# A change to a kernel

A Trainium2 kernel in Tile for eight cores. Each change is traced through the code before it is run; then its result is given, and at the end why.

## The inputs

From the reference program:

~~~python
kernel_name = 'mk_decoder_preln_d1_seqx_r2_f0b5b6'
~~~

The reference program's inputs, by name, type and shape, before any split over the cores:

~~~text
x: bfloat16 [2, 2048, 512]
ctx_1024: bfloat16 [2, 77, 512]
L0_attn_W_q: bfloat16 [512, 512]
L0_attn_W_k: bfloat16 [512, 512]
L0_attn_W_v: bfloat16 [512, 512]
L0_attn_W_o: bfloat16 [512, 512]
L0_ffn_weights: bfloat16 [512, 512]
L0_ffn_scale: bfloat16 [512]
L0_ffn_bias: bfloat16 [512]
~~~

## The kernel

This version passes the check below.

~~~python
import ml_dtypes
import numpy as np
import concourse.bass as bass
from concourse import mybir
B, S, D, H, DK, FC = 2, 2048, 512, 16, 32, 77
EPS = 1e-5
GELU_A = 0.044715
GELU_C = 1.5957691216057308
RC = 4.25
NPT = 18
NQ = 256
XCH = ((0, 0, 512), (1, 0, 512), (2, 0, 512), (3, 0, 256), (3, 256, 256))
OWNER = {0: (0, 0), 1: (0, 256), 2: (1, 0), 3: (1, 256), 4: (2, 0), 5: (2, 256), 6: (3, 0), 7: (4, 0)}
LAST = len(XCH) - 1
BLOCKS = [(0, (0, 1)), (1, (0, 1)), (0, (2,)), (1, (2,)), (0, (3,)), (1, (3,)), (2, (0, 1, 2, 3)), (3, (0, 1, 2, 3))]
BLOCKS += [(c, (4, 5)) for c in range(4)] + [(c, (6, 7)) for c in range(4)] + [(c, tuple(range(8))) for c in range(4, 8)]
def input_shard_spec():
    heads = (("core_b", "hbm"), None)
    return {
        "x": ("core_a", None, None),
        "ctx_1024": ("core_a", None, None),
        "L0_attn_W_q": heads,
        "L0_attn_W_k": heads,
        "L0_attn_W_v": heads,
    }
def _tables():
    inv = 1.0 / 10000.0 ** (np.arange(0, DK, 2, dtype=np.float32) / DK)
    ang = np.arange(S, dtype=np.float32)[None, :] * inv[:, None].astype(np.float32)
    cos = np.repeat(np.cos(ang), 2, axis=0)
    sin = np.repeat(np.sin(ang), 2, axis=0)
    sin[0::2] *= -1.0
    t = np.stack([np.tile(cos, (4, 1)), np.tile(sin, (4, 1))], axis=1)
    t = t.reshape(128, 2, 4, 512).transpose(2, 0, 1, 3)
    return np.ascontiguousarray(t).astype(np.float16)
class Clock:
    LAT = 0.2
    def __init__(self):
        self.t = {"pe": 0.0, "act": 0.0, "dve": 0.0, "pool": 0.0}
        self.mode = None
    def op(self, eng, cost, ready=0.0):
        start = max(self.t[eng], ready + self.LAT)
        self.t[eng] = start + cost
        return self.t[eng]
    def pe(self, cols, mode, ready=0.0):
        start = max(self.t["pe"] + (0.11 if mode != self.mode else 0.0), ready + self.LAT)
        self.mode = mode
        self.t["pe"] = start + cols / 1950.0
        return self.t["pe"]
def kernel(tc, ins, outs):
    nc = tc.nc
    bf, f32, f16, i32 = mybir.dt.bfloat16, mybir.dt.float32, mybir.dt.float16, mybir.dt.int32
    AF, ALU, ET = mybir.ActivationFunctionType, mybir.AluOpType, mybir.EngineType
    x, ctx = ins["x"], ins["ctx_1024"]
    out = outs[0]
    group = [list(range(8))]
    ck = Clock()
    rope_d = nc.inline_tensor(_tables(), name="rope_tables")
    cst = np.zeros((128, 256), np.float32)
    cst[:, :128] = np.eye(128)
    cst[np.arange(128), 128 + (np.arange(128) ^ 1)] = 1.0
    cst_d = nc.inline_tensor(cst.astype(ml_dtypes.bfloat16), name="const_mats")
    pid_pe = nc.tensor.partition_id()
    pid_sp = nc.sync.partition_id()
    slot0 = nc.tensor.snap((pid_pe // 4) * 4)
    tok0 = nc.sync.snap((pid_sp % 4) * 128)
    tok0s = nc.sync.snap((pid_sp % 4) * 64)
    with (
        tc.manual_schedule(engines={ET.PE, ET.Activation, ET.DVE, ET.Pool, ET.SP}),
        tc.sbuf_pool(name="const", bufs=1) as cp,
        tc.sbuf_pool(name="xin", bufs=2) as xp,
        tc.sbuf_pool(name="work", bufs=2) as wp,
        tc.sbuf_pool(name="once", bufs=1) as w1,
        tc.sbuf_pool(name="big", bufs=4) as bp,
        tc.sbuf_pool(name="od", bufs=4) as odp,
        tc.sbuf_pool(name="pt", bufs=NPT // 2) as pp,
        tc.psum_pool(name="ops", bufs=1) as ops,
        tc.psum_pool(name="mps", bufs=2) as mps,
    ):
        sps_pool = tc.psum_pool(name="sps", bufs=1)
        sps = sps_pool.__enter__()
        V_, A_, G_, T_ = nc.vector, nc.scalar, nc.gpsimd, nc.tensor
        xg = [bp.tile([128, 4, 512], bf, name="xg") for grp in range(4)]
        rope = [cp.tile([128, 2, 512], f16, name=f"rope{grp}") for grp in range(4)]
        cmat = cp.tile([128, 256], bf, name="cmat")
        ident, pswap = cmat[:, 0:128], cmat[:, 128:256]
        wraw = {nm: cp.tile([128, 512], bf, name=f"w{nm}") for nm in ("q", "k", "v")}
        A_.preload_act_table_set("natural_log_exp_and_others")
        def load_w(nm):
            nc.sync.dma_start(out=wraw[nm][:], in_=ins[f"L0_attn_W_{nm}"][:, :])
        for n in range(4):
            nc.sync.dma_start(out=xg[0][:, n, :], in_=x[0, n * 128 : (n + 1) * 128, :])
            if n == 0:
                nc.sync.dma_start(out=cmat[:], in_=cst_d[:, :])
        load_w("q")
        load_w("k")
        nc.sync.dma_start(out=rope[0][:], in_=rope_d[0])
        load_w("v")
        for grp in range(1, 4):
            nc.sync.dma_start(
                out=xg[grp][:],
                in_=x[0, grp * 512 : (grp + 1) * 512, :].rearrange("(n p) d -> p n d", p=128),
            )
            nc.sync.dma_start(out=rope[grp][:], in_=rope_d[grp])
        wo_raw = cp.tile([128, 4, 512], bf, name="wo_raw")
        nc.sync.dma_start(out=wo_raw[:], in_=ins["L0_attn_W_o"][:, :].rearrange("(n p) d -> p n d", p=128))
        wf_raw = cp.tile([128, 4, 512], bf, name="wf_raw")
        nc.sync.dma_start(out=wf_raw[:], in_=ins["L0_ffn_weights"][:, :].rearrange("(n p) d -> p n d", p=128))
        ctx_sb = cp.tile([FC, 512], bf, name="ctx_sb")
        nc.sync.dma_start(out=ctx_sb[:], in_=ctx[0, :, :])
        fscale = cp.tile([128, 4], bf, name="fscale")
        with nc.allow_non_contiguous_dma("small per-row scale"):
            nc.sync.dma_start(out=fscale[:], in_=ins["L0_ffn_scale"][:].rearrange("(n p) -> p n", p=128))
        biasb = cp.tile([128, 512], bf, name="biasb")
        nc.sync.dma_start(out=biasb[:], in_=ins["L0_ffn_bias"][:].unsqueeze(0).to_broadcast([128, 512]))
        xown = []
        for j, (grp, qo, nq) in enumerate(XCH):
            n = nq // 4
            t = cp.tile([n, 512], bf, name=f"xown{j}")
            off = tok0 if n == 128 else tok0s
            nc.sync.dma_start(out=t[:], in_=x[0, bass.ds(off + grp * 512 + qo, n), :])
            xown.append(t)
        dummy = cp.tile([128, 512], bf, name="dummy")
        V_.memset(dummy[:], 0.5)
        epsc = cp.tile([128, 1], f32, name="epsc")
        V_.memset(epsc[:], EPS)
        ones = cp.tile([128, 32], bf, name="ones")
        V_.memset(ones[:], 1.0)
        neghalf = cp.tile([128, 4], f32, name="neghalf")
        G_.memset(neghalf[:], -0.5)
        wtile = ops.tile([128, 2, NQ], f32, name="O")
        def warm(n):
            for _ in range(n):
                T_.matmul(wtile[:].rearrange("p a b -> p (a b)"), dummy[:, 0:128], dummy[:], start=True, stop=True)
        warm(8)
        xT = [cp.tile([128, 4, 512], bf, name=f"xT{grp}") for grp in range(4)]
        KT = [cp.tile([128, 512], bf, name=f"K{g}") for g in range(4)]
        QT = [cp.tile([128, 512], bf, name=f"Q{g}") for g in range(4)]
        V = [cp.tile([128, 4, 128], bf, name=f"V{grp}") for grp in range(4)]
        mv = [cp.tile([128, 4, 2], f32, name=f"mv{grp}") for grp in range(4)]
        nb = [cp.tile([128, 4], f32, name=f"nb{grp}") for grp in range(4)]
        rs = [cp.tile([128, 4], f32, name=f"rs{grp}") for grp in range(4)]
        def stats(grp, lo, hi):
            st = wp.tile([128, 2, 6], f32, name="st")
            for n in range(lo, hi):
                V_.bn_stats(st[:, n - lo, :], xg[grp][:, n, :])
            for n in range(lo, hi):
                V_.bn_aggr(mv[grp][:, n, :], st[:, n - lo, :])
        wT = {}
        def score_tile(three):
            return sps.tile([128, 3, 512], f32, name="s3") if three else sps.tile([128, 2, 512], f32, name="s2")
        def wtrans(nm):
            ps = score_tile(nm == "q")
            v = ps[:, 0:2, :].rearrange("p a b -> p (a b)").rearrange("p (d n) -> p d n", n=256)
            for dt in range(4):
                T_.matmul(v[:, dt, :], wraw[nm][:, dt * 128 : (dt + 1) * 128], cmat[:], start=True, stop=True)
            wT[nm] = cp.tile([128, 4, 256], bf, name=f"wT{nm}")
            return v, wT[nm]
        def ln_exp(grp, lo, hi):
            lv = wp.tile([128, 4], f32, name="lv")
            A_.activation(lv[:, lo:hi], mv[grp][:, lo:hi, 1], AF.Ln, bias=epsc[:, 0:1])
            A_.activation(rs[grp][:, lo:hi], lv[:, lo:hi], AF.Exp, scale=-0.5)
        xh = {}
        st23 = cp.tile([128, 2, 6], f32, name="st23")
        def normalise_x(eng, grp, n):
            t = wp.tile([128, 512], bf, name=f"xh{n % 2}")
            if eng is V_:
                V_.tensor_scalar(t[:], xg[grp][:, n, :], mv[grp][:, n, 0:1], rs[grp][:, n : n + 1], ALU.subtract, ALU.mult)
            else:
                G_.tensor_scalar(t[:], xg[grp][:, n, :], rs[grp][:, n : n + 1], nb[grp][:, n : n + 1], ALU.mult, ALU.add)
            xh[grp, n] = t
        def neg_mean_rstd(grp, lo, hi):
            G_.tensor_tensor(out=nb[grp][:, lo:hi], in0=mv[grp][:, lo:hi, 0], in1=rs[grp][:, lo:hi], op=ALU.mult)
            G_.tensor_scalar(nb[grp][:, lo:hi], nb[grp][:, lo:hi], -1.0, 0.0, ALU.mult, ALU.add)
        def group_rstd(grp, lo, hi):
            ve = wp.tile([128, 4], f32, name="ve")
            G_.tensor_scalar(ve[:, lo:hi], mv[grp][:, lo:hi, 1], 1.0, EPS, ALU.mult, ALU.add)
            G_.tensor_tensor(out=rs[grp][:, lo:hi], in0=ve[:, lo:hi], in1=neghalf[:, lo:hi], op=ALU.pow)
            neg_mean_rstd(grp, lo, hi)
        def rope_add(grp, t, dst, sl):
            r = wp.tile([128, 2, 256], bf, name="tt")
            V_.tensor_tensor(out=r[:], in0=t, in1=rope[grp][:, :, sl], op=ALU.mult)
            V_.tensor_tensor(out=dst[:, sl], in0=r[:, 0, :], in1=r[:, 1, :], op=ALU.add)
        def project(nm, t, grp, sl):
            for half in range(2):
                for dt in range(4):
                    T_.matmul(t[:, half, :], wT[nm][:, dt, half * 128 : half * 128 + 128], xT[grp][:, dt, sl], start=dt == 0, stop=dt == 3)
        def bank(t, i):
            return t[:, i, :].rearrange("p (a b) -> p a b", a=2)
        ha, hb = slice(0, 256), slice(256, 512)
        stats(0, 0, 2)
        ln_exp(0, 0, 2)
        psq, tq = wtrans("q")
        V_.bn_stats(st23[:, 0, :], xg[0][:, 2, :])
        normalise_x(V_, 0, 0)
        normalise_x(V_, 0, 1)
        A_.activation(tq[:], psq, AF.Copy)
        x01 = mps.tile([128, 2, 4, 128], bf, name="m")
        for n in range(2):
            for dt in range(4):
                T_.transpose(x01[:, n, dt, :], xh[0, n][:, dt * 128 : (dt + 1) * 128], ident)
        psk, tk = wtrans("k")
        A_.activation(tk[:], psk, AF.Copy)
        warm(3)
        V_.bn_stats(st23[:, 1, :], xg[0][:, 3, :])
        for n in range(2):
            V_.bn_aggr(mv[0][:, 2 + n, :], st23[:, n, :])
        group_rstd(0, 2, 4)
        for n in range(2):
            V_.tensor_copy(xT[0][:, :, n * 128 : (n + 1) * 128], x01[:, n, :, :])
        t2 = score_tile(True)
        t3 = score_tile(False)
        project("q", bank(t2, 0), 0, ha)
        normalise_x(V_, 0, 2)
        normalise_x(V_, 0, 3)
        rope_add(0, bank(t2, 0), QT[0], ha)
        project("k", bank(t3, 0), 0, ha)
        x23 = mps.tile([128, 2, 4, 128], bf, name="m")
        for n in range(2):
            for dt in range(4):
                T_.transpose(x23[:, n, dt, :], xh[0, 2 + n][:, dt * 128 : (dt + 1) * 128], ident)
        A_.activation(xT[0][:, :, 256:512].rearrange("p d (n t) -> p n d t", n=2), x23[:], AF.Copy)
        rope_add(0, bank(t3, 0), KT[0], ha)
        stats(1, 0, 2)
        group_rstd(1, 0, 2)
        ck.t.update(pe=0.0, act=0.0, dve=1.5, pool=1.5)
        k_ready = [0.0] + [1e9] * 7
        q_ready = [0.0] + [1e9] * 7
        v_ready = [1e9] * 8
        s_ready = [0.0, 0.0, 2.5] + [1e9] * 5
        psum = {"free": 0.0, "last": 0.0}
        def released(e):
            psum["free"], psum["last"] = psum["last"], e
            return e
        def evac(cost, e):
            return released(ck.op("dve", cost, e))
        def rotary_q(grp):
            p1 = mps.tile([128, 512], f32, name="m")
            for dt in range(4):
                if dt == 2:
                    yield 0.0, 1024, "hold"
                T_.matmul(p1[:], wT["q"][:, dt, 0:128], xT[grp][:, dt, :], start=dt == 0, stop=dt == 3)
                e = ck.pe(512, "f")
            ps = wp.tile([128, 512], bf, name="p1s")
            V_.tensor_copy(ps[:], p1[:])
            e = evac(0.65, e)
            t1 = wp.tile([128, 512], bf, name="t1")
            V_.tensor_tensor(out=t1[:], in0=ps[:], in1=rope[grp][:, 0, :], op=ALU.mult)
            ck.op("dve", 0.4)
            yield e, 512
            p2 = mps.tile([128, 512], f32, name="m")
            T_.matmul(p2[:], pswap, ps[:], start=True, stop=True)
            e = ck.pe(512, "f", e)
            t2 = wp.tile([128, 512], bf, name="t2")
            V_.tensor_tensor(out=t2[:], in0=p2[:], in1=rope[grp][:, 1, :], op=ALU.mult)
            e = evac(0.65, e)
            V_.tensor_tensor(out=QT[grp][:], in0=t1[:], in1=t2[:], op=ALU.add)
            e = ck.op("dve", 0.45)
            q_ready[2 * grp] = q_ready[2 * grp + 1] = e
        def v_half(hg):
            grp, o = hg // 2, 2 * (hg % 2)
            yield 0.0, 512
            ps = mps.tile([128, 2, 128], f32, name="m")
            for n in range(2):
                if n:
                    yield 0.0, 512, "hold"
                for dt in range(4):
                    T_.matmul(ps[:, n, :], xT[grp][:, dt, (o + n) * 128 : (o + n + 1) * 128], wT["v"][:, dt, :], start=dt == 0, stop=dt == 3)
                e = ck.pe(512, "f")
            V_.tensor_copy(V[grp][:, o : o + 2, :], ps[:])
            v_ready[hg] = evac(0.4, e)
        def rstd_of(hg):
            grp, o = hg // 2, 2 * (hg % 2)
            stats(grp, o, o + 2)
            group_rstd(grp, o, o + 2)
            s_ready[hg] = ck.op("pool", 1.3, ck.op("dve", 1.4))
        def normalised(hg, eng):
            grp, o = hg // 2, 2 * (hg % 2)
            for n in range(o, o + 2):
                normalise_x(eng, grp, n)
                e = ck.op("dve", 0.35, s_ready[hg]) if eng is V_ else ck.op("pool", 0.75, s_ready[hg])
            return e
        def turned(hg, e):
            grp, o = hg // 2, 2 * (hg % 2)
            yield e, 512
            ps = mps.tile([128, 4, 256], bf, name="m")
            for n in range(2):
                if n:
                    yield e, 512, "hold"
                for dt in range(4):
                    T_.transpose(ps[:, dt, n * 128 : (n + 1) * 128], xh[grp, o + n][:, dt * 128 : (dt + 1) * 128], ident)
                e2 = ck.pe(512, "f", e)
            V_.tensor_copy(xT[grp][:, :, o * 128 : o * 128 + 256], ps[:])
            x_ready[hg] = evac(0.65, e2)
        def rotated(nm, hg, pool):
            grp, o = hg // 2, 2 * (hg % 2)
            sl = slice(o * 128, o * 128 + 256)
            dst = KT[grp] if nm == "k" else QT[grp]
            if pool is mps:
                yield x_ready[hg], 1024
            else:
                yield x_ready[hg], 1024, "hold"
            pk = pool.tile([128, 2, 256], f32, name="m" if pool is mps else "O")
            for half in range(2):
                if half:
                    yield 0.0, 1024, "hold"
                for dt in range(4):
                    T_.matmul(pk[:, half, :], wT[nm][:, dt, half * 128 : half * 128 + 128], xT[grp][:, dt, sl], start=dt == 0, stop=dt == 3)
                e = ck.pe(1024, "f", x_ready[hg])
            rope_add(grp, pk[:], dst, sl)
            e = ck.op("dve", 0.65, e)
            if pool is mps:
                released(e)
            (k_ready if nm == "k" else q_ready)[hg] = ck.op("dve", 0.3)
        def keys(hg):
            yield from rotated("k", hg, mps)
        x_ready = [0.0] * 8
        def first_task():
            yield 0.3, 1024
            pk = mps.tile([128, 2, 256], f32, name="m")
            project("k", pk, 0, hb)
            e = ck.pe(2048, "f")
            rope_add(0, pk[:], KT[0], hb)
            evac(0.65, e)
            k_ready[1] = ck.op("dve", 0.3, e)
            e2 = normalised(2, G_)
            yield 0.3, 1024, "hold"
            pq = ops.tile([128, 2, NQ], f32, name="O")
            project("q", pq, 0, hb)
            e = ck.pe(2048, "f")
            rope_add(0, pq[:], QT[0], hb)
            q_ready[1] = ck.op("dve", 0.95, e)
            rstd_of(3)
            yield from turned(2, e2)
            n3 = normalised(3, G_)
            yield from rotated("k", 2, ops)
            yield from turned(3, n3)
            yield from rotated("k", 3, ops)
            rstd_of(4)
            yield from rotated("q", 2, mps)
            n4 = normalised(4, G_)
            yield from rotated("q", 3, ops)
            yield 0.0, 512
            ps = mps.tile([128, 4, 128], bf, name="m")
            for dt in range(4):
                T_.transpose(ps[:, dt, :], wraw["v"][:, dt * 128 : (dt + 1) * 128], ident)
            wT["v"] = cp.tile([128, 4, 128], bf, name="wTv")
            V_.tensor_copy(wT["v"][:], ps[:])
            e = evac(0.4, ck.pe(512, "f"))
            rstd_of(5)
            yield e, 0
            yield from v_half(0)
            yield from v_half(1)
            yield from turned(4, n4)
            n5 = normalised(5, G_)
            yield from v_half(2)
            yield from keys(4)
            rstd_of(6)
            yield from v_half(3)
            yield from turned(5, n5)
            n6 = normalised(6, G_)
            yield from v_half(4)
            yield from keys(5)
            rstd_of(7)
            yield from turned(6, n6)
            n7 = normalised(7, G_)
            yield from v_half(5)
            yield from keys(6)
            yield from turned(7, n7)
            yield from v_half(6)
            yield from keys(7)
            yield from v_half(7)
        def q_task(grp):
            yield 0.0, 1024
            yield from rotary_q(grp)
        late = {}
        def evac_t(dst, src, cols):
            V_.tensor_copy(dst, src)
            return evac(0.065 + cols * 0.52 / 1000, ck.t["pe"])
        def wo_task():
            woT = bp.tile([128, 4, 512], bf, name="xg")
            for g in range(4):
                yield 0.0, 512
                ps = mps.tile([128, 4, 128], bf, name="m")
                for m in range(4):
                    T_.transpose(ps[:, m, :], wo_raw[:, m, g * 128 : (g + 1) * 128], ident)
                ck.pe(512, "f")
                evac_t(woT[:, g, :], ps[:].rearrange("p a b -> p (a b)"), 512)
            late["woT"] = woT
        def wf_task():
            sg = bp.tile([128, 4, 512], bf, name="xg")
            sm = cp.tile([128, 4], f32, name="sgm")
            sst = cp.tile([128, 4, 6], f32, name="sst")
            smv = cp.tile([128, 4, 2], f32, name="smv")
            fs = cp.tile([128, 4], f32, name="fs32")
            V_.tensor_copy(fs[:], fscale[:])
            for n in range(4):
                G_.tensor_scalar(sg[:, n, :], wf_raw[:, n, :], 0.0, 2.0, ALU.is_ge, ALU.mult)
                e = ck.op("pool", 2.1)
            yield e, 0
            for n in range(4):
                V_.bn_stats(sst[:, n, :], sg[:, n, :])
                ck.op("dve", 0.65)
                yield ck.t["pe"] + 0.6, 0
            for n in range(4):
                V_.bn_aggr(smv[:, n, :], sst[:, n, :])
            V_.tensor_copy(sm[:], smv[:, :, 0])
            for n in range(4):
                V_.tensor_scalar(sg[:, n, :], sg[:, n, :], sm[:, n : n + 1], fs[:, n : n + 1], ALU.subtract, ALU.mult)
                e = ck.op("dve", 0.33)
                if n % 2:
                    yield ck.t["pe"] + 0.6, 0
            wfT = bp.tile([128, 4, 512], bf, name="xg")
            for dt in range(4):
                yield e, 512
                ps = mps.tile([128, 4, 128], bf, name="m")
                for n in range(4):
                    T_.transpose(ps[:, n, :], sg[:, n, dt * 128 : (dt + 1) * 128], ident)
                ck.pe(512, "f")
                evac_t(wfT[:, dt, :], ps[:].rearrange("p a b -> p (a b)"), 512)
            late["wfT"] = wfT
        def ctx_task():
            cm = cp.tile([FC, 1], f32, name="cm")
            cc = w1.tile([FC, 512], bf, name="cc")
            V_.tensor_reduce(out=cm[:], in_=ctx_sb[:], axis=mybir.AxisListType.X, op=ALU.add)
            V_.tensor_scalar(cm[:], cm[:], 1.0 / 512.0, None, ALU.mult)
            V_.tensor_scalar(cc[:], ctx_sb[:], cm[:, 0:1], None, ALU.subtract)
            yield ck.op("dve", 1.2), 512
            cT = cp.tile([128, 4, FC], bf, name="cT")
            ps = mps.tile([128, 4, 128], bf, name="m")
            for dt in range(4):
                T_.transpose(ps[:, dt, 0:FC], cc[:, dt * 128 : (dt + 1) * 128], ident[0:FC, 0:FC])
            ck.pe(512, "f")
            evac_t(cT[:], ps[:, :, 0:FC], 4 * FC)
            late["cT"] = cT
        fin = {}
        def tmp(shape, dt, final, name):
            return (fin["pool"] if final else mps).tile(shape, dt, name=name if final else "m")
        def row_rstd(src, n):
            st = wp.tile([128, 6], f32, name="lst")
            V_.bn_stats(st[:n], src)
            m = wp.tile([128, 2], f32, name="lmv")
            V_.bn_aggr(m[:n], st[:n])
            e = ck.op("dve", 0.75)
            r = wp.tile([128, 1], f32, name="lrs")
            ve = wp.tile([128, 1], f32, name="lve")
            G_.tensor_scalar(ve[:n], m[:n, 1:2], 1.0, EPS, ALU.mult, ALU.add)
            G_.tensor_tensor(out=r[:n], in0=ve[:n], in1=neghalf[:n, 0:1], op=ALU.pow)
            return r, ck.op("pool", 0.9, e)
        def transposed(src, n, final):
            ps = tmp([128, 4, 128], bf, final, "fxt")
            for dt in range(4):
                T_.transpose(ps[:, dt, :n], src[:n, dt * 128 : (dt + 1) * 128], ident[:n, :n])
            e = ck.pe(512, "f")
            xt = wp.tile([128, 4, 128], bf, name="lxt")
            if final:
                A_.activation(xt[:, :, :n], ps[:, :, :n], AF.Copy)
            else:
                V_.tensor_copy(xt[:, :, :n], ps[:, :, :n])
                e = evac(0.4, e)
            return xt, e
        def tail(j, rcv, ready, final):
            grp, qo, nq = XCH[j]
            n = nq // 4
            if not final:
                yield ready, 1024
            wo = tmp([128, 512], f32, final, "fwo")
            if final:
                T_.matmul(wo[:n], ident[:n, :n], xown[j][:], start=True, stop=False)
            for g in range(4):
                if g == 2 and not final:
                    yield 0.0, 1024, "hold"
                T_.matmul(wo[:n], rcv[:, bass.ds(slot0 + g, 1), :], late["woT"][:, g, :], start=g == 0 and not final, stop=g == 3)
                e = ck.pe(512, "f", ready)
            x1 = wp.tile([128, 512], bf, name="x1")
            if final:
                A_.activation(x1[:n], wo[:n], AF.Copy)
                r, er = row_rstd(wo[:n], n)
            else:
                V_.tensor_tensor(out=x1[:n], in0=wo[:n], in1=xown[j][:], op=ALU.add)
                e = evac(0.65, e)
                r, er = row_rstd(x1[:n], n)
            yield e, 512
            xt, e = transposed(x1, n, final)
            yield e, 400
            hp = tmp([128, FC], f32, final, "fsm")
            for dt in range(4):
                T_.matmul(hp[:n], xt[:, dt, :n], late["cT"][:, dt, :], start=dt == 0, stop=dt == 3)
            e = ck.pe(400, "f", e)
            g = wp.tile([128, FC], bf, name="g")
            if final or fin.get("gelu"):
                A_.activation(g[:n], hp[:n], AF.Gelu_apprx_tanh, scale=r[:n, 0:1])
                e = max(e, er) + 0.5
                released(e)
            else:
                h = wp.tile([128, FC], f32, name="h")
                V_.tensor_scalar(h[:n], hp[:n], r[:n, 0:1], None, ALU.mult)
                evac(0.15, max(e, er))
                u = wp.tile([128, FC], f32, name="u")
                V_.tensor_tensor(out=u[:n], in0=h[:n], in1=h[:n], op=ALU.mult)
                V_.scalar_tensor_tensor(out=u[:n], in0=u[:n], scalar=1.0 / GELU_A, in1=h[:n], op0=ALU.add, op1=ALU.mult)
                e = ck.op("dve", 0.5)
                while ck.t["act"] < e and not state.get("drain"):
                    yield max(e - 2.5, ck.t["pe"] + 0.15), 0
                A_.activation(u[:n], u[:n], AF.Exp, scale=-GELU_C * GELU_A)
                e = ck.op("act", 0.15, e)
                V_.tensor_scalar(u[:n], u[:n], 1.0, None, ALU.add)
                V_.reciprocal(u[:n], u[:n])
                V_.tensor_tensor(out=g[:n], in0=u[:n], in1=h[:n], op=ALU.mult)
                e = ck.op("dve", 1.0, e)
            if final:
                op = tmp([128, 512], f32, final, "fop")
                T_.matmul(op[:n], ident[:n, :n], x1[:n], start=True, stop=False)
            yield e, 128
            gp = tmp([128, 128], bf, final, "fsm")
            T_.transpose(gp[:FC, :n], g[:n], ident[:n, :n])
            gT = wp.tile([128, 128], bf, name="gT")
            V_.tensor_copy(gT[:FC, :n], gp[:FC, :n])
            e = evac(0.15, ck.pe(128, "f", e))
            yield e, 512
            if not final:
                op = tmp([128, 512], f32, final, "fop")
            T_.matmul(op[:n], gT[:FC, :n], ctx_sb[:], start=not final, stop=True)
            e = ck.pe(512, "f", e)
            x2 = wp.tile([128, 512], bf, name="x2")
            if final:
                A_.activation(x2[:n], op[:n], AF.Copy)
                r, er = row_rstd(op[:n], n)
            else:
                V_.tensor_tensor(out=x2[:n], in0=op[:n], in1=x1[:n], op=ALU.add)
                e = evac(0.65, e)
                r, er = row_rstd(x2[:n], n)
            yield e, 512
            xt, e = transposed(x2, n, final)
            while "wfT" not in late:
                yield ck.t["pe"] + 0.5, 0
            yield e, 1024
            yp = tmp([128, 512], f32, final, "fwo")
            for dt in range(4):
                if dt == 2:
                    yield 0.0, 1024, "hold"
                T_.matmul(yp[:n], xt[:, dt, :n], late["wfT"][:, dt, :], start=dt == 0, stop=dt == 3)
                e = ck.pe(512, "f", e)
            y = wp.tile([128, 512], bf, name="y")
            V_.scalar_tensor_tensor(out=y[:n], in0=yp[:n], scalar=r[:n, 0:1], in1=biasb[:n], op0=ALU.mult, op1=ALU.add)
            evac(0.65, max(e, er))
            V_.tensor_scalar(y[:n], y[:n], 100.0, -100.0, ALU.min, ALU.max)
            yo = xp.tile([n, 512], bf, name=f"yo{n}")
            V_.tensor_tensor(out=yo[:], in0=x2[:n], in1=y[:n], op=ALU.add)
            ck.op("dve", 0.6)
            ev = (xp if n == 64 else w1).tile([n, 8, 512], bf, name=f"ev{n}")
            with tc.collective(replica_groups=group, shared_outs=[ev[:]], sems=1) as cc:
                cc.remote_dma_broadcast_einops(ev[:], yo[:], remote_sem=cc.sems[0], repeat="R p f -> S p R f")
                cc.wait_inc(cc.sems[0], 16, acquire=[ev[:]])
            t0 = grp * 512 + qo
            for b in range(2):
                nc.sync.dma_start(out=out[b, t0 : t0 + nq, :].rearrange("(r p) f -> p r f", p=n), in_=ev[:, 4 * b : 4 * b + 4, :])
        def warm_tail(k):
            if "warm" not in fin:
                fin["warm"] = fin["pool"].tile([128, 512], f32, name="fwarm")
            for _ in range(k):
                T_.matmul(fin["warm"][:], dummy[:, 0:128], dummy[:], start=True, stop=True)
        def pool_reciprocal(o, e):
            z = odp.tile([128, NQ], f32, name="rz")
            t = w1.tile([128, NQ], f32, name="rt")
            V_.tensor_scalar(z[:].bitcast(i32), o.bitcast(i32), 0x7FFFFFFF, None, ALU.bitwise_xor)
            e = ck.op("dve", 0.33, e)
            mul = lambda a, b, c: G_.tensor_tensor(out=a, in0=b, in1=c, op=ALU.mult)
            mul(t[:], o, z[:])
            G_.tensor_scalar(t[:], t[:], 1.0, -2.0 * RC, ALU.mult, ALU.add)
            mul(z[:], z[:], t[:])
            mul(t[:], o, z[:])
            G_.tensor_scalar(t[:], t[:], 1.0, 2.0 * RC * RC, ALU.mult, ALU.add)
            mul(z[:], z[:], t[:])
            return z, ck.op("pool", 3.5, e)
        snd = {}
        def normalise(c, o, e):
            X, off = OWNER[c]
            n = XCH[X][2] // 4
            if X not in snd:
                snd[X] = xp.tile([128, 8, n], bf, name=f"snd{n}")
            dst = [snd[X][:, lo + off // n : lo + (off + NQ) // n, :].rearrange("p a b -> p (a b)") for lo in (0, 4)]
            if c < 5:
                w, e = pool_reciprocal(o[:, 1, :], e)
                G_.tensor_tensor(out=w[:], in0=o[:, 0, :], in1=w[:], op=ALU.mult)
                for d in dst:
                    G_.tensor_scalar(d, w[:], -1.0 / RC**4, 0.0, ALU.mult, ALU.add)
                e = ck.op("pool", 1.5, e)
            else:
                r = w1.tile([128, NQ], f32, name="rcp")
                if X < LAST:
                    V_.reciprocal(r[:], o[:, 1, :])
                    e = ck.op("dve", 1.7, e)
                else:
                    lr = w1.tile([128, NQ], f32, name="lr")
                    A_.activation(lr[:], o[:, 1, :], AF.Ln)
                    A_.activation(r[:], lr[:], AF.Exp, scale=-1.0)
                    A_.preload_act_table_set("gelu_apprx_tanh_and_others")
                    fin["gelu"] = True
                V_.tensor_tensor(out=dst[0], in0=o[:, 0, :], in1=r[:], op=ALU.mult)
                V_.tensor_copy(dst[1], dst[0])
                e = ck.op("dve", 0.55, e)
            return e
        def exchange(X, e):
            n = XCH[X][2] // 4
            rcv = xp.tile([128, 8, n], bf, name=f"rcv{n}")
            with tc.collective(replica_groups=group, shared_outs=[rcv[:]], sems=1) as cc:
                cc.remote_dma_broadcast_einops(rcv[:], snd[X][:], remote_sem=cc.sems[0], rearrange="R p S f -> S p R f")
                cc.wait_inc(cc.sems[0], 16, acquire=[rcv[:]])
            tasks.append(tail(X, rcv, e + 2.5, X == LAST))
        tasks = [first_task(), q_task(2), wo_task(), ctx_task(), wf_task(), q_task(3)]
        Ptile, exp_end = {}, {}
        avq = []
        state = {"O": None, "o_free": 0.0, "width": 1}
        od, begun = {}, set()
        left = {X: sum(len(k) for c, k in BLOCKS if OWNER[c][0] == X) for X in range(len(XCH))}
        parts = {c: sum(1 for d, _ in BLOCKS if d == c) for c, _ in BLOCKS}
        active = []
        def heads():
            while len(active) < state["width"] and tasks:
                advance([tasks.pop(0), None], new=True)
            held = [a for a in active if len(a[1]) > 2]
            return held or active
        def advance(a, new=False):
            try:
                a[1] = next(a[0])
                if new:
                    active.append(a)
            except StopIteration:
                if not new:
                    active.remove(a)
        def ready_at(a):
            w = a[1]
            return w[0] if len(w) > 2 or w[1] == 0 else max(w[0], psum["free"])
        def av_ready(c, kp, first, last):
            e = max(exp_end[c, kp], v_ready[kp])
            return max(e, state["o_free"]) if first else e
        def emit_av():
            c, kp, first, last = avq.pop(0)
            e = av_ready(c, kp, first, last)
            X, off = OWNER[c]
            if first:
                state["O"] = ops.tile([128, 2, NQ], f32, name="O")
            O = state["O"]
            kg = kp // 2
            for which in range(2):
                for f in range(2):
                    kn = 2 * (kp % 2) + f
                    for h in range(4):
                        lhsT = V[kg][:, kn, 32 * h : 32 * h + 32] if which == 0 else ones[:]
                        T_.matmul(
                            O[32 * h : 32 * h + 32, which, :], lhsT, Ptile[c, kp, h][:, f, :],
                            start=first and f == 0 and which == 0, stop=last and f == 1, tile_position=(0, 32 * h), skip_group_check=True,
                        )
                    e2 = ck.pe(NQ, "c", e)
            if not last:
                left[X] -= 1
                return
            left[X] -= 1
            if X == LAST:
                exchange(X, normalise(c, O, e2))
                return
            if c not in od:
                od[c] = odp.tile([128, 2, NQ], f32, name="od")
            if c in begun:
                V_.tensor_tensor(out=od[c][:], in0=O[:], in1=od[c][:], op=ALU.add)
            else:
                V_.tensor_copy(od[c][:], O[:])
            begun.add(c)
            state["o_free"] = e2 = ck.op("dve", 0.65, e2)
            parts[c] -= 1
            if parts[c] == 0:
                e2 = normalise(c, od[c], e2)
            if left[X] == 0:
                exchange(X, e2)
        def fill(limit, AVMAX):
            kind = None
            while True:
                now = ck.t["pe"]
                if now >= limit:
                    return
                hs = heads()
                slack = SLACK
                fit = [a for a in hs if ready_at(a) + ck.LAT <= now + 0.05 and now + a[1][1] / 1950.0 + 0.1 <= limit + slack]
                av_ok = avq and av_ready(*avq[0]) + ck.LAT <= now + 0.05 and now + 0.64 <= limit + slack
                if kind == "av" and len(avq) <= 7:
                    fit = [a for a in fit if a[1][1] == 0 or len(a[1]) > 2 or now + a[1][1] / 1950.0 + 0.1 <= limit]
                if kind == "f" and len(avq) <= 7:
                    av_ok = av_ok and now + 0.64 <= limit
                if av_ok and len(avq) > AVMAX:
                    emit_av()
                    kind = "av"
                elif fit:
                    kind = "f" if fit[0][1][1] else kind
                    advance(fit[0])
                elif av_ok:
                    kind = "av"
                    emit_av()
                else:
                    nxt = [ready_at(a) for a in hs] + ([av_ready(*avq[0])] if avq else [])
                    nxt = [v for v in nxt if now < v + ck.LAT < limit]
                    if not nxt:
                        return
                    ck.t["pe"] = min(nxt) + ck.LAT
        SLACK = 0.6
        hist = []
        units = []
        for c, kps in BLOCKS:
            for kp in kps:
                for h in range(4):
                    units.append((c, kp, h, kp == kps[0], kp == kps[-1]))
        u1, nbatch = 0, 0
        while u1 < len(units):
            u0, size = u1, 2 if nbatch % 2 else 3
            u1, nbatch = u0 + size, nbatch + 1
            state["width"] = 2 if u0 >= 100 else 1
            AVMAX = 5 if u0 < 110 else 3
            batch = units[u0:u1]
            while True:
                need = max(max(k_ready[kp], q_ready[c]) for c, kp, _, _, _ in batch)
                now = ck.t["pe"]
                if need <= now + 0.3:
                    break
                hs = heads()
                if hs and ready_at(hs[0]) <= now + 0.05 and (need > 1e8 or now + hs[0][1][1] / 1950.0 <= need + 0.3):
                    advance(hs[0])
                elif avq and av_ready(*avq[0]) <= now and now + 0.65 <= need:
                    emit_av()
                else:
                    ck.t["pe"] = min([need] + [ready_at(a) for a in hs[:1] if ready_at(a) > now + 0.05])
            nb_ = len(batch)
            s = score_tile(size == 3)
            sv = s[:].rearrange("p b (f n) -> p b f n", f=2)
            for f in range(2):
                for i, (c, kp, h, _, _) in enumerate(batch):
                    kn, qo = 2 * (kp % 2) + f, NQ * (c % 2)
                    T_.matmul(
                        sv[:, i, f, :], KT[kp // 2][32 * h : 32 * h + 32, kn * 128 : (kn + 1) * 128], QT[c // 2][32 * h : 32 * h + 32, qo : qo + NQ],
                        start=True, stop=True, tile_position=(32 * h, 0),
                    )
            e = ck.pe(2 * NQ, "r", hist[-2] if len(hist) > 1 else 0.0)
            pt = pp.tile([128, size, 2, NQ], bf, name=f"pt_{size}")
            A_.activation(pt[:, :nb_], sv[:, :nb_], AF.Exp, scale=DK ** -0.5)
            e = ck.op("act", 0.051 + 0.4267 * nb_, e)
            hist.append(e)
            for i, (c, kp, h, first, last) in enumerate(batch):
                Ptile[c, kp, h] = pt[:, i]
                if h == 3:
                    exp_end[c, kp] = e
                    avq.append((c, kp, first, last))
            while len(avq) > (NPT * 5) // 8 - 3:
                if v_ready[avq[0][1]] > 1e8:
                    advance(heads()[0])
                else:
                    emit_av()
            if u1 >= len(units):
                break
            fill(hist[-2] + ck.LAT if len(hist) > 1 else ck.t["pe"], AVMAX)
        state["drain"], state["width"] = True, 3
        sps_pool.__exit__(None, None, None)
        fin_pool = tc.psum_pool(name="fps", bufs=1)
        fin["pool"] = fin_pool.__enter__()
        while avq or heads():
            now = ck.t["pe"]
            hs = heads()
            hs = [a for a in hs if len(a[1]) > 2] or sorted(hs, key=lambda a: not a[0].gi_frame.f_locals.get("final"))
            fit = [a for a in hs if len(a[1]) > 2 or ready_at(a) <= now + 0.2]
            if avq and av_ready(*avq[0]) <= now + 0.2:
                emit_av()
            elif fit:
                advance(fit[0])
            else:
                nxt = min([ready_at(a) for a in hs] + [av_ready(*v) for v in avq[:1]])
                if nxt > now + 0.5:
                    warm_tail(1)
                    ck.t["pe"] += 0.27
                else:
                    ck.t["pe"] = nxt
        fin_pool.__exit__(None, None, None)
~~~

## The check

Each version is built for the chip and then run in the instruction-level simulator with its race detector on. The run must end, and the outputs must be finite and agree with the reference within bounds. A version can fail by a data race, a semaphore race, a deadlock, NaN or inf, wrong values, a read of memory that it has not written, or a refusal by the build. The simulator fills memory that was never written with NaN and refuses most reads of bytes that still belong to an earlier tile. Tile gives a tile its slot at its first write; tiles of one tag take their slots in the order in which the code first writes them, while other ready work may be reordered; a deadlock over slots is found when the kernel is built.

## Change 1, to the kernel above

~~~diff
--- before.py
+++ after.py
@@ -435,14 +435,14 @@
         fin = {}
         def tmp(shape, dt, final, name):
             return (fin["pool"] if final else mps).tile(shape, dt, name=name if final else "m")
-        def row_rstd(src, n):
-            st = wp.tile([128, 6], f32, name="lst")
+        def row_rstd(src, n, final):
+            st = (w1 if final else wp).tile([128, 6], f32, name="lst" + "f" * final)
             V_.bn_stats(st[:n], src)
-            m = wp.tile([128, 2], f32, name="lmv")
+            m = (w1 if final else wp).tile([128, 2], f32, name="lmv" + "f" * final)
             V_.bn_aggr(m[:n], st[:n])
             e = ck.op("dve", 0.75)
-            r = wp.tile([128, 1], f32, name="lrs")
-            ve = wp.tile([128, 1], f32, name="lve")
+            r = (w1 if final else wp).tile([128, 1], f32, name="lrs" + "f" * final)
+            ve = (w1 if final else wp).tile([128, 1], f32, name="lve" + "f" * final)
             G_.tensor_scalar(ve[:n], m[:n, 1:2], 1.0, EPS, ALU.mult, ALU.add)
             G_.tensor_tensor(out=r[:n], in0=ve[:n], in1=neghalf[:n, 0:1], op=ALU.pow)
             return r, ck.op("pool", 0.9, e)
@@ -451,7 +451,7 @@
             for dt in range(4):
                 T_.transpose(ps[:, dt, :n], src[:n, dt * 128 : (dt + 1) * 128], ident[:n, :n])
             e = ck.pe(512, "f")
-            xt = wp.tile([128, 4, 128], bf, name="lxt")
+            xt = (w1 if final else wp).tile([128, 4, 128], bf, name="lxt" + "f" * final)
             if final:
                 A_.activation(xt[:, :, :n], ps[:, :, :n], AF.Copy)
             else:
@@ -471,14 +471,14 @@
                     yield 0.0, 1024, "hold"
                 T_.matmul(wo[:n], rcv[:, bass.ds(slot0 + g, 1), :], late["woT"][:, g, :], start=g == 0 and not final, stop=g == 3)
                 e = ck.pe(512, "f", ready)
-            x1 = wp.tile([128, 512], bf, name="x1")
+            x1 = (w1 if final else wp).tile([128, 512], bf, name="x1" + "f" * final)
             if final:
                 A_.activation(x1[:n], wo[:n], AF.Copy)
-                r, er = row_rstd(wo[:n], n)
+                r, er = row_rstd(wo[:n], n, final)
             else:
                 V_.tensor_tensor(out=x1[:n], in0=wo[:n], in1=xown[j][:], op=ALU.add)
                 e = evac(0.65, e)
-                r, er = row_rstd(x1[:n], n)
+                r, er = row_rstd(x1[:n], n, final)
             yield e, 512
             xt, e = transposed(x1, n, final)
             yield e, 400
@@ -486,7 +486,7 @@
             for dt in range(4):
                 T_.matmul(hp[:n], xt[:, dt, :n], late["cT"][:, dt, :], start=dt == 0, stop=dt == 3)
             e = ck.pe(400, "f", e)
-            g = wp.tile([128, FC], bf, name="g")
+            g = (w1 if final else wp).tile([128, FC], bf, name="g" + "f" * final)
             if final or fin.get("gelu"):
                 A_.activation(g[:n], hp[:n], AF.Gelu_apprx_tanh, scale=r[:n, 0:1])
                 e = max(e, er) + 0.5
@@ -513,7 +513,7 @@
             yield e, 128
             gp = tmp([128, 128], bf, final, "fsm")
             T_.transpose(gp[:FC, :n], g[:n], ident[:n, :n])
-            gT = wp.tile([128, 128], bf, name="gT")
+            gT = (w1 if final else wp).tile([128, 128], bf, name="gT" + "f" * final)
             V_.tensor_copy(gT[:FC, :n], gp[:FC, :n])
             e = evac(0.15, ck.pe(128, "f", e))
             yield e, 512
@@ -521,14 +521,14 @@
                 op = tmp([128, 512], f32, final, "fop")
             T_.matmul(op[:n], gT[:FC, :n], ctx_sb[:], start=not final, stop=True)
             e = ck.pe(512, "f", e)
-            x2 = wp.tile([128, 512], bf, name="x2")
+            x2 = (w1 if final else wp).tile([128, 512], bf, name="x2" + "f" * final)
             if final:
                 A_.activation(x2[:n], op[:n], AF.Copy)
-                r, er = row_rstd(op[:n], n)
+                r, er = row_rstd(op[:n], n, final)
             else:
                 V_.tensor_tensor(out=x2[:n], in0=op[:n], in1=x1[:n], op=ALU.add)
                 e = evac(0.65, e)
-                r, er = row_rstd(x2[:n], n)
+                r, er = row_rstd(x2[:n], n, final)
             yield e, 512
             xt, e = transposed(x2, n, final)
             while "wfT" not in late:
@@ -540,7 +540,7 @@
                     yield 0.0, 1024, "hold"
                 T_.matmul(yp[:n], xt[:, dt, :n], late["wfT"][:, dt, :], start=dt == 0, stop=dt == 3)
                 e = ck.pe(512, "f", e)
-            y = wp.tile([128, 512], bf, name="y")
+            y = (w1 if final else wp).tile([128, 512], bf, name="y" + "f" * final)
             V_.scalar_tensor_tensor(out=y[:n], in0=yp[:n], scalar=r[:n, 0:1], in1=biasb[:n], op0=ALU.mult, op1=ALU.add)
             evac(0.65, max(e, er))
             V_.tensor_scalar(y[:n], y[:n], 100.0, -100.0, ALU.min, ALU.max)
@@ -712,8 +712,8 @@
         while u1 < len(units):
             u0, size = u1, 2 if nbatch % 2 else 3
             u1, nbatch = u0 + size, nbatch + 1
-            state["width"] = 2 if u0 >= 100 else 1
-            AVMAX = 5 if u0 < 110 else 3
+            state["width"] = 3 if u0 >= 100 else 1
+            AVMAX = 5 if u0 < 110 else 5
             batch = units[u0:u1]
             while True:
                 need = max(max(k_ready[kp], q_ready[c]) for c, kp, _, _, _ in batch)
@@ -762,17 +762,12 @@
         while avq or heads():
             now = ck.t["pe"]
             hs = heads()
-            hs = [a for a in hs if len(a[1]) > 2] or sorted(hs, key=lambda a: not a[0].gi_frame.f_locals.get("final"))
-            fit = [a for a in hs if len(a[1]) > 2 or ready_at(a) <= now + 0.2]
-            if avq and av_ready(*avq[0]) <= now + 0.2:
+            nxt = min(hs, key=ready_at) if hs else None
+            if avq and (not hs or av_ready(*avq[0]) <= max(now, ready_at(nxt))) and not (hs and len(nxt[1]) > 2):
                 emit_av()
-            elif fit:
-                advance(fit[0])
-            else:
-                nxt = min([ready_at(a) for a in hs] + [av_ready(*v) for v in avq[:1]])
-                if nxt > now + 0.5:
-                    warm_tail(1)
-                    ck.t["pe"] += 0.27
-                else:
-                    ck.t["pe"] = nxt
+            elif len(nxt[1]) > 2 or ready_at(nxt) <= now + 0.6:
+                advance(nxt)
+            else:
+                warm_tail(1)
+                ck.t["pe"] += 0.27
         fin_pool.__exit__(None, None, None)
~~~

### Trace

1. The diff, hunk by hunk.
 - `row_rstd` gains `final`; `st`, `m`, `r`, `ve` come from `w1` (bufs=1) under `lstf`, `lmvf`, `lrsf`, `lvef` for the final tail, else from `wp` as before.
 - `transposed`: `xt` becomes `lxtf` in `w1` when final.
 - `tail`: `x1f`, `gf`, `gTf`, `x2f`, `yf` in `w1` when final; the three `row_rstd` call pairs pass `final`.
 - Batch loop: `width` goes from 2 to 3 from u0 >= 100; AVMAX from u0 >= 110 goes from 3 to 5.
 - Drain loop: selection is now the earliest `ready_at`; the final-first sort is gone; a filler matmul is issued when nothing is due within 0.6.
 No PSUM tag, semaphore or shape changes.

2. Names and arguments. `"lst" + "f" * final` needs an integer-like `final`; `tasks.append(tail(X, rcv, e + 2.5, X == LAST))` gives a bool, so the name is `lst` or `lstf`. `transposed(src, n, final)` already had the argument. All `row_rstd` calls pass three arguments.

3. SBUF bytes per partition, each tile rounded up to 32.
 - `const`: rope 8192, cmat 512, wraw 3072, wo_raw and wf_raw 8192, ctx 1024, fscale 32, biasb 1024, xown 5120, dummy 1024, epsc 32, ones 64, neghalf 32, xT 16384, K/Q/V 12288, mv 128, nb and rs 256, st23 64, wTq and wTk 4096, wTv 1024, the four small wf tiles 192, cm 32, cT 640: 63424.
 - `xin`: (yo 1024+1024, ev64 8192, snd 2048+1024, rcv 2048+1024) x 2 = 32768.
 - `once` before: cc 1024, ev128 8192, rt, rcp, lr 3072 = 12288.
 - `work`: 11552 x 2 = 23104. `big` 16384. `od` (2048+1024) x 4 = 12288. `pt` (3072+2048) x 9 = 46080.
 - Before: 206336. Added: four small 128, lxtf, x1f, x2f, yf 4096, gf 160, gTf 256 = 4640. After: 210976.
 The Trainium skill's SBUF page leaves about 208 KiB = 212992 usable on trn2. Roughly 1,900 bytes remain: tight, but it fits on this count.

4. Can one slot be too few for the final tags? There is a single final tail (X = 4). `lrsf`: the first `r` is read by `A_.activation(g[:n], hp[:n], AF.Gelu_apprx_tanh, scale=r[:n, 0:1])`, emitted before the second `row_rstd`. `lxtf`: the first is read by the four `hp` matmuls, the second written after `op`. `lstf`, `lmvf`, `lvef` are consumed inside one `row_rstd` call. `x1f` is read by its transposes and by `T_.matmul(op[:n], ident[:n, :n], x1[:n], ...)`, and allocated once. Every reuse wait is for an instruction already emitted.

5. Partial writes: the final tail has n = 64, and x1f, gf, x2f, yf are written and read at `[:n]`. `gT[:FC, :n]` is written and read over the same range; `xt[:, :, :n]` likewise. Nothing unwritten is read.

6. Width 3: do three non-final tails need three slots of the two-slot `wp` tags? `x1` of tail A is held until its `x2` add on DVE; a third `x1` written on DVE before that add would deadlock. The units give the spacing. 64 pairs x 4 = 256 units. Chunks 0 and 1 end at unit 112 (X 0), chunks 2 and 3 at 128 (X 1), chunk 5 at 192 (X 2), chunk 6 at 224 (X 3), chunk 7 at 256 (X 4). At about 0.43 modelled time per unit, 80 units lie between X 0 and X 2, some 34, and 64 between X 1 and X 2, some 27. A tail has about 6200 PE columns, about 3.2 of PE time plus latency. The modelled PE has spare time in each batch: scores cost 0.26 and one AV pair 0.26 against over 1.0 of ACT. Tails 0 and 1 should therefore end before tail 2 starts. X 3 is 32 units after X 2, about 14, so at most two non-final tails overlap.

7. Can tails 0 and 1 stall on `while "wfT" not in late`? `wf_task` stands fifth in `tasks`, ahead of every tail; `width` 3 starts it no later than before. If tail 0 waits there, it holds `x2`, `lrs` and `lxt`, and tail 1 may pass it; two tails in flight was already the limit at width 2. `big` has four slots: xg0..3, then woT, sg and wfT take slots whose readers (`normalise_x`) are long emitted.

8. PSUM `m` (two slots) under three tasks. A task keeps an `m` tile across a yield only when that yield is marked "hold" (`wo`, `yp`, `p1`, `v_half`, `turned`, `rotated`), and `heads()` returns `held or active`. New tasks started inside `heads()` run only to their first yield: tails yield at once, `ctx_task` and `wf_task` issue DVE or Pool work without `m`. The final tail starts with `wo` from the separate `fps` pool. So one open `m` tile at most.

9. AVMAX 5. The hard cap is `len(avq) > (NPT * 5) // 8 - 3`, i.e. 8. Eight pairs are 32 units; the 18 `pt` tiles hold 45. AVs stay first-in first-out, so the `ops` tile and `od` order do not move. The value 5 was already used below unit 110.

10. Could exchange(4) come before `fin["pool"]` exists? The last pair enters avq in the last batch; after it only the loop down to 8 entries runs, then `break`. That loop pops from the front while more than 8 remain, so the last pair is emitted in the drain, after `fin_pool.__enter__()`.

11. Drain control flow. If `hs` is empty the loop condition guarantees avq, and `not hs` sends it to `emit_av`. If avq is empty, hs is not, so `nxt` is set. The filler branch adds 0.27 to `ck.t["pe"]`, so a finite `ready_at` is reached. A tail waiting on wfT yields pe + 0.5, within 0.6, and could spin if `wf_task` were unfinished; by step 6 it is finished long before. Filler goes to `fwarm`, a bank of its own: fwo, fxt, fsm, fop, fwarm make five, the five that s3 and s2 freed.

12. The removed sort put the final tail first. Now a non-final tail 3 may interleave with it, but they share no compute tag any more; yo64, ev64 and rcv64 have two slots in `xin` for tails 3 and 4. The final tail's first matmuls on `rcv` wait for remote writes that the cores' sends supply; the same build-time order runs on every core. If tail 3 emits its Exp after the Gelu preload, the Trainium skill says the compiler puts a table load before an activation that needs one: slow, not wrong.

13. Weighing. No certain fault appears. Remaining risks are the roughly 1,900 spare SBUF bytes, and slot order between two non-final tails when one overtakes the other under earliest-ready selection. The riskiest new access is the final tail's single-slot `lrsf`/`lxtf` reuse, closed by the Gelu activation and `hp` matmuls emitted before the second allocation. The forecast is that the version passes.

Verdict before the run: it passes the check (chance of passing: 74 in 100).

### Result

The version passed the check.

## Why change 1 passed

A near version deadlocked:

~~~text
concourse.bass_interp.DeadlockException: Deadlock detected!
Tile x1_2988 (needed by I-2989, InstActivation from kernel.py::476) is waiting for a slot of tag 'x1' (without tag= or offset=, a tile's tag is its name) of pool 'work' (bufs=2); all of that tag's slots are held by x1_2611, x1_2902.
If the tiles on a line above must be live at the same time, raise bufs= for their tag or give some of them another tag.
Core 0, ins I-2991, InstBNStats from kernel.py::440 deadlocked waiting for instruction I-2989, InstActivation from kernel.py::476 to complete in instruction I-2991
[cut]
~~~

From that version to this one (the hunks that bear on the fault; 6 others are left out):

~~~diff
--- before.py
+++ after.py
@@ -472,12 +472,12 @@
                 T_.matmul(wo[:n], rcv[:, bass.ds(slot0 + g, 1), :], late["woT"][:, g, :], start=g == 0 and not final, stop=g == 3)
                 e = ck.pe(512, "f", ready)
-            x1 = wp.tile([128, 512], bf, name="x1")
+            x1 = (w1 if final else wp).tile([128, 512], bf, name="x1" + "f" * final)
             if final:
                 A_.activation(x1[:n], wo[:n], AF.Copy)
-                r, er = row_rstd(wo[:n], n)
+                r, er = row_rstd(wo[:n], n, final)
             else:
                 V_.tensor_tensor(out=x1[:n], in0=wo[:n], in1=xown[j][:], op=ALU.add)
                 e = evac(0.65, e)
-                r, er = row_rstd(x1[:n], n)
+                r, er = row_rstd(x1[:n], n, final)
             yield e, 512
             xt, e = transposed(x1, n, final)
@@ -714,5 +714,5 @@
             u1, nbatch = u0 + size, nbatch + 1
             state["width"] = 3 if u0 >= 100 else 1
-            AVMAX = 5 if u0 < 110 else 3
+            AVMAX = 5 if u0 < 110 else 5
             batch = units[u0:u1]
             while True:
@@ -763,16 +763,11 @@
             now = ck.t["pe"]
             hs = heads()
-            hs = [a for a in hs if len(a[1]) > 2] or sorted(hs, key=lambda a: not a[0].gi_frame.f_locals.get("final"))
-            fit = [a for a in hs if len(a[1]) > 2 or ready_at(a) <= now + 0.2]
-            if avq and av_ready(*avq[0]) <= now + 0.2:
+            nxt = min(hs, key=ready_at) if hs else None
+            if avq and (not hs or av_ready(*avq[0]) <= max(now, ready_at(nxt))) and not (hs and len(nxt[1]) > 2):
                 emit_av()
-            elif fit:
-                advance(fit[0])
-            else:
-                nxt = min([ready_at(a) for a in hs] + [av_ready(*v) for v in avq[:1]])
-                if nxt > now + 0.5:
-                    warm_tail(1)
-                    ck.t["pe"] += 0.27
-                else:
-                    ck.t["pe"] = nxt
+            elif len(nxt[1]) > 2 or ready_at(nxt) <= now + 0.6:
+                advance(nxt)
+            else:
+                warm_tail(1)
+                ck.t["pe"] += 0.27
         fin_pool.__exit__(None, None, None)
~~~

The place most easily broken is the `x1` tag of `work`, which has two slots. A tail holds `x1` until its `op` step: the non-final path reads it in `in1=x1[:n]`, the final path in `ident[:n, :n], x1[:n]`. With `width` 3, two earlier tails can hold both slots while the final tail asks for a third.

The near version shows it. `x1_2988` is needed by `InstActivation`, which is the final path's `A_.activation(x1[:n], wo[:n], AF.Copy)`, while `x1_2611` and `x1_2902` hold the slots. The bn_stats behind it, I-2991, waits on I-2989. `tc.manual_schedule` lists VectorE, so it keeps the written order here, and the older tails' `x2` adds, which would free the slots, likely sit behind that bn_stats. The message does not print that last link.

Here the line `x1 = (w1 if final else wp).tile([128, 512], bf, name="x1" + "f" * final)` gives the final tail its own tag `x1f`. There is one final tail, so one slot is enough; non-final tails keep two `wp` slots. The other final tags do the same for the final tail's other `work` tiles. The AVMAX and drain-loop edits also differ, so the pair of runs does not isolate the tag change, but the message names the tag. The rule comes from the message: tiles live at the same time need more slots or another tag.

On a chip. No chip run of this version is shown, and a pass in the simulator leaves that open.

The trace in hindsight. The forecast was right. Step 4 decided it by checking the `x1f` and other single-slot lifetimes; step 6 raised the same deadlock for three non-final tails but closed it on guessed timing.

Step 12's "they share no compute tag any more" holds, and it is the point that bears on the near version's deadlock: the final tail's PSUM tiles come from `fps` and the others' from `m`, and its `work` tiles now have tags of their own. The `xin` tags stay shared with two slots each, as that step says.

Three smaller statements are false. Step 1 counts three `row_rstd` call pairs, but `tail` has two. Step 6 puts one AV pair at 0.26, but `emit_av` calls `ck.pe(NQ, "c", e)` four times, which is about 0.53; and a batch of two units gives ACT about 0.90, not over 1.0. Step 11 cites step 6 for `wf_task` being finished, but step 6 does not treat it; step 7 only says that it starts no later than before.

Recounted: 4640 bytes added, 206336 + 4640 = 210976, roughly 1,900 left under about 212,800; the sums agree. The pass settles the space doubt and the slot order for this schedule.

To carry over. When a Tile scheduling change lets one more task run at once, count the live tiles of each tag against `bufs`, including a final task whose tiles are first written on another engine.
